# A change to a kernel

A Trainium2 kernel in raw Bass. Each change is traced through the code before it is run; then its result is given, and at the end why.

## The inputs

From the reference program:

~~~python
kernel_name = 'mk_gps_d4_gnn_r16_1f8160'
~~~

The reference program's inputs, by name, type and shape:

~~~text
x: float32 [3125, 256]
src: int32 [50000]
dst: int32 [50000]
edge_weight: float32 [50000]
L0_gnn_W: float32 [256, 256]
L0_gnn_att_src: float32 [4, 64]
L0_gnn_att_dst: float32 [4, 64]
L0_gnn_bias: float32 [256]
L0_gnn_gamma: float32 [256]
L0_gnn_beta: float32 [256]
L0_mix_w_qkv: float32 [256, 768]
L0_mix_b_qkv: float32 [768]
L0_mix_kln_g: float32 [32]
L0_mix_kln_b: float32 [32]
L0_mix_vln_g: float32 [32]
L0_mix_vln_b: float32 [32]
L0_mix_w1: float32 [256, 256]
L0_mix_b1: float32 [256]
L0_mix_w2: float32 [256, 256]
L0_mix_b2: float32 [256]
L0_ffn_gate_w: float32 [256, 8]
L0_ffn_gate_b: float32 [8]
L0_ffn_W1: float32 [8, 256, 512]
L0_ffn_b1: float32 [8, 512]
L0_ffn_W2: float32 [8, 512, 256]
L0_ffn_b2: float32 [8, 256]
L1_gnn_c1_w1: float32 [256, 256]
L1_gnn_c1_b1: float32 [256]
L1_gnn_c1_w2: float32 [256, 256]
L1_gnn_c1_b2: float32 [256]
L1_gnn_c1_g: float32 [256]
L1_gnn_c1_b: float32 [256]
L1_gnn_bn1_g: float32 [256]
L1_gnn_bn1_b: float32 [256]
L1_gnn_c2_w1: float32 [256, 256]
L1_gnn_c2_b1: float32 [256]
L1_gnn_c2_w2: float32 [256, 256]
L1_gnn_c2_b2: float32 [256]
L1_gnn_c2_g: float32 [256]
L1_gnn_c2_b: float32 [256]
L1_gnn_bn2_g: float32 [256]
L1_gnn_bn2_b: float32 [256]
L1_mix_W_qkv: float32 [256, 384]
L1_mix_W_out: float32 [128, 256]
L1_mix_b_out: float32 [256]
L1_ffn_Wg: float32 [256, 8]
L1_ffn_bg: float32 [8]
L1_ffn_bias: float32 [8]
L1_ffn_W1: float32 [8, 256, 512]
L1_ffn_b1: float32 [8, 512]
L1_ffn_W2: float32 [8, 512, 256]
L1_ffn_b2: float32 [8, 256]
L2_gnn_W: float32 [256, 256]
L2_gnn_att_src: float32 [8, 32]
L2_gnn_att_dst: float32 [8, 32]
L2_gnn_bias: float32 [256]
L2_gnn_gamma: float32 [256]
L2_gnn_beta: float32 [256]
L2_mix_W_qkv: float32 [256, 768]
L2_mix_b_qkv: float32 [768]
L2_mix_W_out: float32 [256, 256]
L2_mix_b_out: float32 [256]
L2_ffn_attention_mask: float32 [8, 1, 1, 256]
L2_ffn_wr: float32 [256, 1]
L2_ffn_br: float32 [1]
L2_ffn_w1: float32 [256, 1024]
L2_ffn_b1: float32 [1024]
L2_ffn_w2: float32 [1024, 256]
L2_ffn_b2: float32 [256]
L3_gnn_W1: float32 [256, 512]
L3_gnn_b1: float32 [512]
L3_gnn_W2: float32 [512, 512]
L3_gnn_b2: float32 [512]
L3_gnn_W3: float32 [512, 256]
L3_gnn_b3: float32 [256]
L3_mix_wq: float32 [256, 256]
L3_mix_wk: float32 [256, 256]
L3_mix_wv: float32 [256, 256]
L3_mix_wo: float32 [256, 256]
L3_mix_bo: float32 [256]
L3_mix_ln_k_g: float32 [64]
L3_mix_ln_k_b: float32 [64]
L3_mix_ln_v_g: float32 [64]
L3_mix_ln_v_b: float32 [64]
L3_ffn_Wr: float32 [256, 8]
L3_ffn_br: float32 [8]
L3_ffn_ln_g: float32 [8, 256]
L3_ffn_ln_b: float32 [8, 256]
L3_ffn_W1: float32 [8, 256, 1024]
L3_ffn_b1: float32 [8, 1024]
L3_ffn_W2: float32 [8, 1024, 256]
L3_ffn_b2: float32 [8, 256]
~~~

## The kernel

This version passes the check below. Parts that the changes do not touch are left out, as marked.

~~~python
import numpy as np
import concourse.bass as bass
from concourse import mybir
from contextlib import ExitStack
F32 = mybir.dt.float32
BF16 = mybir.dt.bfloat16
U16 = mybir.dt.uint16
I32 = mybir.dt.int32
ALU = mybir.AluOpType
ACT = mybir.ActivationFunctionType
AX = mybir.AxisListType.X
N, D, E = 3125, 256, 50000
P, T = 125, 25
CH = [(c * 500, 500) for c in range(4)] + [(2000 + c * 375, 375) for c in range(3)]
# ... lines 15 to 19 left out
        self.sems, self.value, self.steps = {}, {}, {}
# ... lines 21 to 26 left out
    def put(self, name, *key, by=1):
        v = self.value[name] = self.value.get(name, 0) + by
        assert v < 32000, name
        if key:
            self.steps[key] = (name, v)
        return self.sem(name), by
    def land(self, name, *key):
        return self.put(name, *key, by=16)
    def of(self, *key):
        name, v = self.steps.get(key, ("none", 1))
        return self.sem(name), v
    def last(self, name):
        return self.sem(name), self.value[name]
# ... lines 40 to 45 left out
    def clear(self):
        self.held = [None] * 8
    def take(self, *key, lo=0, hi=8):
        n = self.n[lo, hi] = self.n.get((lo, hi), 0) + 1
        i = lo + n % (hi - lo)
        before, self.held[i], self.where[key] = self.held[i], key, i
        return self.aps[i], before
    def of(self, *key):
        return self.aps[self.where.get(key, 0)]
# ... lines 55 to 62 left out
def bcast(v, n, k=1):
    s = list(v.shape)
    return v.unsqueeze(k).broadcast_to(s[:k] + [n] + s[k:])
def rows(v, n):
    return v.rearrange("(t p) f -> p t f", p=n)
def program(nc, inp, out):
    ctx = ExitStack()
    book = Book(lambda name: ctx.enter_context(nc.semaphore(name)))
    put, land, of, last = book.put, book.land, book.of, book.last
    arena = ctx.enter_context(nc.sbuf_tensor("arena", [128, WORDS], F32))
    banks = Banks([ctx.enter_context(nc.psum_tensor(f"bank{i}", [128, 512], F32)) for i in range(8)])
    def at(off, *dims, p=P, dt=F32):
        n = int(np.prod(dims))
        words = n if dt in (F32, I32) else (n + 1) // 2
        assert off + words <= WORDS, (off, words)
        v = arena[0:p, off:off + words]
        if dt != F32:
            v = v.bitcast(dt)
            v = v[:, 0:n]
        if len(dims) == 2:
            v = v.rearrange("p (a b) -> p a b", a=dims[0])
        elif len(dims) == 3:
            v = v.rearrange("p (a b c) -> p a b c", a=dims[0], b=dims[1])
        return v
    def dd(name, shape, dt=F32):
        return nc.dram_tensor(name, shape, dt, kind="Internal").ap()
    def vec_n(name):
        src = inp[name] if len(inp[name].shape) == 1 else inp[name].rearrange("a b -> (a b)")
        return src.partition_broadcast(P)
    def mat(src):
        return src.rearrange("(k p) f -> p k f", p=128)
    def vec_t(sp, dst, src):
        return sp.dma_start(dst, src.rearrange("(k p) -> p k", p=128), allow_slow_non_contiguous=True)
# ... lines 96 to 99 left out
    X0, XN0, S0 = 0, 6400, 12800
    K0 = 49700
    Q0 = K0 - 4500
    X = at(X0, T, D)
    XN = at(XN0, T, D)
    XT = at(S0, 2, N, p=128)
# ... lines 106 to 108 left out
    bmask32 = at(K0 + 264, 128, p=128)
# ... lines 110 to 169 left out
        for i, (t0, t1) in enumerate(HALVES):
# ... lines 171 to 190 left out
    def norm_tiles_act(e, g, src, dst):
        for i, (t0, t1) in enumerate(HALVES):
# ... lines 193 to 195 left out
            for t in range(t0, t1):
                if t % 2:
                    e.activation(dst[:, t, :], src[:, t, :], ACT.Identity, bias=rs2[:, t:t + 1],
                                 scale=rs[:, t:t + 1]).then_inc(*put("norm_s", g, "tile", t))
    def turn_pe(e, g, src, ready):
        for c, (n0, w) in enumerate(CH):
            for kk in range(2):
# ... lines 203 to 210 left out
                ins.then_inc(*put("turn_p", g, "turn", c, kk))
    def turn_dve(e, g, dst):
        for c, (n0, w) in enumerate(CH):
            e.wait_ge(*of(g, "turn", c, 0))
            e.tensor_copy(dst[:, 0, n0:n0 + w], banks.of(g, "turned", c, 0)[:, 0:w]).then_inc(
                *put("turn_v", g, "turned", c, 0))
    def turn_act(e, g, dst):
        for c, (n0, w) in enumerate(CH):
            e.wait_ge(*of(g, "turn", c, 1))
            e.activation(dst[:, 1, n0:n0 + w], banks.of(g, "turned", c, 1)[:, 0:w], ACT.Copy).then_inc(
# ... lines 221 to 229 left out
    def lin_n_pe(e, g, srcT, k, W, f, tiles, f0=0, bias=None, sem="lin_p", lo=0, hi=8):
        for t in tiles:
            ps, before = banks.take(g, "out", t, lo=lo, hi=hi)
            if before:
                e.wait_ge(*of(*before))
            odd = bias is not None and t % 2
            for kk in range(k):
                ins = e.matmul(ps[0:P, 0:f], srcT[:, kk, t * P:(t + 1) * P], W[:, kk, f0:f0 + f], start=(kk == 0),
                               stop=(kk == k - 1 and not odd))
            if odd:
                ins = e.matmul(ps[0:P, 0:f], ones[0:1, 0:P], bias, start=False, stop=True)
            ins.then_inc(*put(sem, g, "mm", t))
    def add_x_dve(e, g, t, sem):
        e.wait_ge(*of(g, "mm", t))
        e.tensor_tensor(X[:, t, :], banks.of(g, "out", t)[0:P, 0:D], X[:, t, :], ALU.add).then_inc(
# ... lines 245 to 477 stand in the diff
        due = [next(s, LATE) for s in steps]
        def upto(k):
            while due and min(due) <= k:
                i = due.index(min(due))
# ... lines 482 to 487 stand in the diff
    M3 = S0 + 27446
    m3W = [at(M3 + i * 512, 2, D, p=128) for i in range(3)]
# ... lines 490 to 496 left out
    def unit3(u):
        t, k = UNITS[u]
        v = (m3kN, m3vN)[k][:, t:t + 5, :]
        tt = m3tmp[:, u % 2 * 5:u % 2 * 5 + 5, :]
        return (v, v.rearrange("p t (h c) -> p (t h) c", c=64), tt, tt.rearrange("p t (h c) -> p (t h) c", c=64),
                m3s[u % 3][0], m3s[u % 3][1], m3prm[2 * k], m3prm[2 * k + 1])
    def l3_mix_sp(e):
        for i, name in ((1, "wkT"), (2, "wvT"), (0, "wqT")):
            e.dma_start(m3W[i], mat(inp[name])).then_inc(*land("mix_w"))
        for v, name in zip(m3prm, ("ln_k_g", "ln_k_b", "ln_v_g", "ln_v_b")):
            e.dma_start(v, vec_n("L3_mix_" + name)).then_inc(*land("mix_w"))
        e.dma_start(m3wo, mat(inp["woT"])).then_inc(*land("mix_w"))
        e.dma_start(m3bo, vec_n("L3_mix_bo")).then_inc(*land("mix_w", "m3", "loads"))
    def l3_mix_pe(e):
        g = "m3"
        yield 0
        e.wait_ge(*of(g, "centred"))
        for u in range(len(UNITS) + 1):
            if u < len(UNITS):
                t0, k = UNITS[u]
                for j in range(5):
                    yield U3 * u + 4 * j
                    lin_n_pe(e, g + "kv"[k], XT, 2, m3W[1 + k], D, (t0 + j,), sem="mix_p", **PROJ)
            if u and u % 2 == 0:
                if u == 2:
                    pair = [banks.take(g, "kvs", k, **PAIR)[0] for k in range(2)]
# ... lines 523 to 532 left out
        for ci, (n0, w) in enumerate(CH):
# ... lines 534 to 564 left out
    def l3_mix_act(e):
        g = "m3"
        def squares(u):
            v, vv, tt, tv, s2, s3, gg, bb = unit3(u)
            for t in range(UNITS[u][0], UNITS[u][0] + 5):
                if u == t == 0:
                    e.wait_ge(*of("d3a", "u", T - 1))
                e.wait_ge(*of(g + "kv"[UNITS[u][1]], "mm", t))
                e.activation((m3kN, m3vN)[UNITS[u][1]][:, t, :], banks.of(g + "kv"[UNITS[u][1]], "out", t)[0:P, 0:D],
                             ACT.Copy).then_inc(*put("mix_s", g + "kv"[UNITS[u][1]], "out", t))
            if u > 1:
                e.wait_ge(*of(g, "summed", u - 2))
            e.wait_ge(*last("mix_s"))
            e.activation(tt, v, ACT.Square).then_inc(*put("mix_s", g, "squared", u))
        def std(u):
            s2, s3 = unit3(u)[4:6]
            e.wait_ge(*of(g, "spread", u))
            e.activation(s3, s2, ACT.Sqrt).then_inc(*put("mix_s", g, "std", u))
# ... lines 583 to 585 left out
        for ci, (n0, w) in enumerate(CH):
# ... lines 587 to 602 left out
            settle(e, e.tensor_reduce(m3mean, v, AX, ALU.add), "mix_v")
            settle(e, e.tensor_scalar(m3mean, m3mean, 1.0 / 64, None, ALU.mult), "mix_v")
            settle(e, e.tensor_tensor(v, v, bcast(m3mean, 64, 2), ALU.subtract), "mix_v", "m3", "centred")
        e.tensor_tensor(X, X, bcast(m3bo, T), ALU.add).then_inc(*put("mix_v", "m3", "biased"))
    def l3_mix_dve(e):
        g = "m3"
        def spread(u):
            v, vv, tt, tv, s2, s3, gg, bb = unit3(u)
            yield U3 * u + 24
            e.wait_ge(*of(g, "squared", u))
            e.tensor_reduce(s2, tv, AX, ALU.add).then_inc(*put("heads_v", g, "summed", u))
            yield U3 * u + 25
            e.wait_ge(*last("heads_v"))
            e.tensor_scalar(s2, s2, 1.0 / 64, 1e-5, ALU.mult, ALU.add).then_inc(*put("heads_v", g, "spread", u))
        def scale(u):
            v, vv, tt, tv, s2, s3, gg, bb = unit3(u)
            yield U3 * u + 29
            e.wait_ge(*of(g, "std", u))
            e.reciprocal(s3, s3).then_inc(*put("heads_v"))
            yield U3 * u + 30
            e.wait_ge(*last("heads_v"))
            e.tensor_tensor(vv, vv, bcast(s3, 64, 2), ALU.mult).then_inc(*put("heads_v"))
            yield U3 * u + 33
            e.wait_ge(*last("heads_v"))
            e.tensor_tensor(vv, vv, bcast(gg, 20), ALU.mult).then_inc(*put("heads_v"))
            yield U3 * u + 36
            e.wait_ge(*last("heads_v"))
            e.tensor_tensor(vv, vv, bcast(bb, 20), ALU.add).then_inc(*put("heads_v", g, "headed", u))
# ... lines 631 to 636 left out
            e.scalar_tensor_tensor(out=m3kvs[:, k, :], in0=banks.of(g, "kvs", k)[:, 0:128], scalar=1.0 / N, in1=bmask64,
                                   op0=ALU.mult, op1=ALU.mult).then_inc(*put("mix_v", g, "kvs", k))
        for ci, (n0, w) in enumerate(CH):
# ... lines 640 to 655 left out
        for ci, (n0, w) in enumerate(CH):
# ... lines 657 to 677 left out
        ps, before = banks.take(g, "ctx", **HIGH)
# ... lines 679 to 685 left out
        for ci, (n0, w) in enumerate(CH):
# ... lines 687 to 713 left out
        for ci, (n0, w) in enumerate(CH):
# ... lines 715 to 730 left out
        for ci, (n0, w) in enumerate(CH):
# ... lines 732 to 742 left out
        for ci, (n0, w) in enumerate(CH):
            yield 8 * ci + 4
            e.wait_ge(*of(g, "kT", ci))
            e.tensor_reduce(m1sm[:, 4 + ci:5 + ci], m1kT[:, n0:n0 + w], AX, ALU.max).then_inc(*put("mix_v"))
        yield 60
        e.wait_ge(*last("mix_v"))
        e.tensor_reduce(m1sm[:, 0:1], m1sm[:, 4:4 + len(CH)], AX, ALU.max, negate=True).then_inc(*put("mix_v", g, "max"))
        for t0 in range(0, T, 5):
# ... lines 751 to 760 left out
        e.tensor_scalar(m1sm[:, 2:3], m1sm[:, 2:3], 32.0 ** -0.5, None, ALU.mult).then_inc(*put("mix_v"))
# ... lines 762 to 766 left out
        for ci, (n0, w) in enumerate(CH):
# ... lines 768 to 969 left out
            e.tensor_scalar(m2var[:, r], mv[:, r, 1], float(D), 1e-7, ALU.mult, ALU.add).then_inc(*put("mix_v", g, "kvar", b))
# ... lines 971 to 987 left out
            e.tensor_scalar(m2cn[:, 0:2], m2cn[:, 0:2], 1e-12, None, ALU.max).then_inc(*put("mix_v"))
# ... lines 989 to 992 left out
            e.tensor_scalar(m2cn[:, 4:6], m2cn[:, 2:4], float(N) ** -0.5, None, ALU.mult).then_inc(*put("mix_v"))
# ... lines 994 to 997 left out
                e.tensor_scalar(m2kv[:, k, :], ps[:, 0:D], m2cn[:, 4 + k:5 + k], None, ALU.mult).then_inc(*put("mix_v"))
                e.tensor_scalar(m2sk[:, k:k + 1], ps[:, D:D + 1], m2cn[:, 4 + k:5 + k], None, ALU.mult).then_inc(*put("mix_v"))
# ... lines 1000 to 1035 left out
            e.tensor_scalar(sc[:, 0:n], sc[:, 0:n], 1e-12, None, ALU.max).then_inc(*put("mix_v"))
# ... lines 1037 to 1043 left out
    def settle(e, ins, sem, *key):
        ins.then_inc(*put(sem, *key))
        e.wait_ge(*last(sem))
# ... lines 1047 to 1098 left out
        for t0 in range(0, T, 5):
# ... lines 1100 to 1119 left out
        for i, t0 in enumerate(range(0, T, 5)):
# ... lines 1121 to 1149 left out
        ps, before = banks.take(g, "logits")
# ... lines 1151 to 1165 left out
        ps, before = banks.take(g, "rows_")
# ... lines 1167 to 1246 left out
        ps = banks.of(g, "logits")[0:P, 0:200].rearrange("p (t e) -> p t e", e=8)
# ... lines 1248 to 1288 left out
        settle(e, e.scalar_tensor_tensor(out=m.R, in0=bcast(m.st, T), scalar=float(SLOTS), in1=m.R, op0=ALU.mult,
                                         op1=ALU.add), "moe_v")
# ... lines 1291 to 1297 left out
        settle(e, e.scalar_tensor_tensor(out=m.slo, in0=m.shi, scalar=-128.0, in1=m.sl, op0=ALU.mult, op1=ALU.add), "moe_v")
# ... lines 1299 to 1313 left out
        ps = banks.of(g, "rows_")
# ... lines 1315 to 1317 left out
        settle(e, e.scalar_tensor_tensor(out=m.rid, in0=ps[:, 64:128], scalar=float(P), in1=m.rno, op0=ALU.mult, op1=ALU.add),
               "moe_v")
# ... lines 1320 to 1363 left out
        for i, t0 in enumerate(range(0, T, 5)):
# ... lines 1365 to 1391 left out
        ps, before = banks.take(g, "w")
# ... lines 1393 to 1400 left out
        ps, before = banks.take(g, "wT")
# ... lines 1402 to 1405 left out
        for ci, (n0, w) in enumerate(CH):
# ... lines 1407 to 1428 left out
        for ci, (n0, w) in enumerate(CH):
# ... lines 1430 to 1446 left out
        for ci, (n0, w) in enumerate(CH):
# ... lines 1448 to 1473 left out
    KC = 416
# ... lines 1475 to 1679 left out
        settle(e, e.scalar_tensor_tensor(out=pBASE[0:P, :], in0=pTOT[0:P, :], scalar=128.0, in1=pUP[0:P, :], op0=ALU.mult,
                                         op1=ALU.add), "prep_v")
# ... lines 1682 to 1782 left out
        ps, before = banks.take("o", "rb")
# ... lines 1784 to 1791 left out
        ps, before = banks.take("o", "ends2")
# ... lines 1793 to 1858 left out
    def pass_pe(e, m, steps=None, room=None):
        upto = beside(steps)
        for k in range(KC):
            upto(k)
            ps, before = banks.take(m.g, "added", k, **(room or {}))
            if before:
                e.wait_ge(*of(*before))
            e.wait_ge(*of(m.g, "onehot", k))
            if m.heads:
                e.wait_ge(*of(m.g, "extra", k))
                e.wait_ge(*of(m.g, "weighed", k))
            else:
                e.wait_ge(*of(m.g, "rows", k))
            e.matmul(ps[0:P, 0:m.full], m.S[k % SRING], m.G[k % RING], start=True, stop=True).then_inc(
                *put("pass_p", m.g, "summed", k))
        upto(9 * KC)
    def pass_act(e, m, steps=None):
        upto = beside(steps)
        for k in range(KC):
            upto(k)
            if k >= RING:
                e.wait_ge(*of(m.g, "summed", k - RING))
            e.activation(m.G[k % RING][:, m.width:m.full], m.extra[:, k, :], ACT.Copy).then_inc(
                *put("pass_s", m.g, "extra", k))
        upto(9 * KC)
    def pass_dve(e, m, steps=None):
# ... lines 1885 to 1901 left out
        def add(k):
# ... lines 1903 to 1907 left out
            e.wait_ge(*of(m.g, "summed", k))
# ... lines 1909 to 1923 left out
    class Gat:
        def __init__(self, g, pre, H, C, eps, ng):
# ... lines 1926 to 1940 left out
            self.asad = at(S0 + 12850, 2, 200)[:, :, 0:H * T].rearrange("p a (h t) -> p a h t", t=T)
# ... lines 1942 to 1950 stand in the diff
            self.as_ = at(XN0, KC, H, p=128)
            self.ds_ = at(S0 + 6250, KC, 2 * H, p=128)
            self.F = [at(B + 4096 * i, H, 512, p=ROWS) for i in range(2)]
            self.back = at(S0 + 6250, H, KC, p=128)
# ... lines 1955 to 1962 left out
    gats = [Gat("a0", "L0_gnn", 4, 64, 1e-16, 9), Gat("a2", "L2_gnn", 8, 32, 0.0, 12)]
    def source_sp(e, a):
        e.dma_start(a.W[:, :, 0:D], mat(inp[a.pre + "_W"])).then_inc(*land("gat_w"))
        for v, name in zip(a.att, ("_att_src", "_att_dst")):
            e.dma_start(v, inp[a.pre + name].rearrange("a b -> (a b)").partition_broadcast(128)).then_inc(
                *land("gat_w", a.g, "loads"))
        e.wait_ge(*of(a.g, "ones"))
        for t0 in range(0, T, 5):
# ... lines 1971 to 1976 left out
    def source_pe(e, a):
        e.wait_ge(*of(a.g, "weights"))
        lin_n_pe(e, a.g, XT, 2, a.W, D + 2 * a.H, range(T))
    def source_act(e, a):
        for t in range(1, T, 2):
            e.wait_ge(*of(a.g, "mm", t))
            ps = banks.of(a.g, "out", t)[0:P, :]
            e.activation(a.h1[:, t, :, 0:a.C], ps[:, 0:D].rearrange("p (h c) -> p h c", c=a.C), ACT.Copy).then_inc(
                *put("gat_s"))
            e.activation(a.asad[:, :, :, t], ps[:, D:D + 2 * a.H].rearrange("p (a h) -> p a h", a=2), ACT.Copy).then_inc(
                *put("gat_s", a.g, "out", t))
    def source_dve(e, a):
        e.memset(a.h1[:, :, :, a.C], 1.0).then_inc(*put("gat_v", a.g, "ones"))
        e.wait_ge(*of(a.g, "loads"))
# ... lines 1991 to 1994 left out
        for t in range(0, T, 2):
            e.wait_ge(*of(a.g, "mm", t))
# ... lines 1997 to 2004 left out
        settle(e, e.scalar_tensor_tensor(out=a.slN, in0=a.slN, scalar=0.2, in1=a.slN, op0=ALU.mult, op1=ALU.max), "gat_v")
# ... lines 2006 to 2013 left out
    def logits_sp(e, a):
        for i in range(KC // 16):
            if i > 1:
                e.wait_ge(*of(a.g, "looked", i - 2))
            for j, src in enumerate((SLR, DLR, STR)):
                if i >= a.looks and j != 1:
# ... lines 2020 to 2027 stand in the diff
            ps, before = banks.take(a.g, "dt", q)
# ... lines 2029 to 2037 left out
        for n in range(6 * H):
# ... lines 2039 to 2042 left out
                e.wait_ge(*of(a.g, "dt", n // 6))
# ... lines 2044 to 2049 stand in the diff
            e.wait_ge(*of(a.g, "hots", i))
            for c in range(16 // per if i < a.looks else 0):
# ... lines 2052 to 2061 left out
            for c in range(H // 4):
# ... lines 2063 to 2066 left out
                for j in range(per2):
                    k = c * per2 + j
                    ins = e.matmul(ps[:, j * 6 * H:(j + 1) * 6 * H], dl[:, k * 128:(k + 1) * 128],
# ... lines 2070 to 2084 stand in the diff
            settle(e, e.tensor_tensor(a.tmp, src, a.hi[i], ALU.subtract), "logit_v")
            settle(e, e.tensor_copy(a.mid[i], a.tmp), "logit_v")
            settle(e, e.tensor_tensor(a.lo[i], a.tmp, a.mid[i], ALU.subtract), "logit_v", a.g, "parts")
        for s in range(3):
            e.tensor_copy(a.as3[s], (a.hi, a.mid, a.lo)[s][0].rearrange("p h t -> p (h t)")).then_inc(*put("logit_v"))
        e.tensor_scalar(a.big.rearrange("p (h t) -> p h t", t=T), bcast(iotaL[0:T, 0:T], H), iotaP[0:T, :], -BIG,
# ... lines 2091 to 2095 left out
        for n in range(6 * H):
            if n % 2 == 0:
# ... lines 2098 to 2103 stand in the diff
                e.wait_ge(*of(a.g, "piece", i))
                for j, v in enumerate(a.pieces[i % 2]):
# ... lines 2106 to 2130 left out
        settle(e, e.scalar_tensor_tensor(out=a.as_, in0=a.as_, scalar=0.2, in1=a.as_, op0=ALU.mult, op1=ALU.max), "logit_v")
        settle(e, e.tensor_tensor(a.ex, a.as_, a.ds_[:, :, H:2 * H], ALU.max), "logit_v", a.g, "logits")
    def largest_pe(e, a):
# ... lines 2134 to 2165 left out
        for i in range(2):
            e.wait_ge(*of(a.g, "scanned", i))
            for h in range(H):
# ... lines 2169 to 2171 left out
                for g in range(4):
                    gg = 3 - g if i else g
# ... lines 2174 to 2253 left out
    def join_dve(e, a):
        H, C = a.H, a.C
        W = H * (C + 1)
# ... lines 2257 to 2525 left out
    def l3_gnn_act(e):
        l3_mix_act(e)
        for ci, (n0, w) in enumerate(CH):
# ... lines 2529 to 2533 left out
            for oo in range(4):
                e.wait_ge(*of("d3a", "tmm", ci, oo))
                e.activation(d3hT[:, oo, n0:n0 + w], banks.of("d3a", "t", ci, oo)[:, 0:w], ACT.Tanh,
                             bias=d3b1[:, oo:oo + 1]).then_inc(*put("deg_s", "d3a", "t", ci, oo))
        scaled_act(e, "d3c", d3acc2, 512)
        for ci, (n0, w) in enumerate(CH):
            for kk in range(4):
                e.wait_ge(*of("d3c", "turn", ci, kk))
                e.activation(d3hT[:, kk, n0:n0 + w], banks.of("d3c", "h", ci, kk)[:, 0:w], ACT.Tanh,
                             bias=d3b2[:, kk:kk + 1]).then_inc(*put("deg_s", "d3c", "h", ci, kk))
        scaled_act(e, "d3e", d3acc, D)
    def l3_gnn_dve(e):
# ... lines 2546 to 2574 left out
        for t0 in range(0, T, 5):
            e.tensor_tensor(X[:, t0:t0 + 5, :], X[:, t0:t0 + 5, :], bcast(d3b3, 5), ALU.add).then_inc(*put("deg_v"))
# ... lines 2577 to 2583 left out
    def fence(e, k):
        e.drain().then_inc(book.sem("fence"), 1)
        e.wait_ge(book.sem("fence"), 4 * k)
    def tensor_program(e):
        banks.clear()
        r = rest(e, 1)
        prep_pe(e)
        fence(e, 1)
        banks.clear()
# ... lines 2593 to 2602 stand in the diff
        r = rest(e, r + 1)
        banks.clear()
        logits_pe(e, gats[0])
# ... lines 2606 to 2612 stand in the diff
        r = rest(e, r + 1)
        banks.clear()
# ... lines 2615 to 2617 left out
        banks.clear()
# ... lines 2619 to 2621 left out
        banks.clear()
        moe_pe(e, moes[1])
        norm_pe(e, "n2")
        r = rest(e, r + 1)
        banks.clear()
# ... lines 2627 to 2632 stand in the diff
        banks.clear()
        pass_pe(e, gats[1].run, l2_mix_pe(e), LOW3)
        r = rest(e, r + 1)
        banks.clear()
# ... lines 2637 to 2646 left out
        banks.clear()
        moe_pe(e, moes[2])
    def scalar_program(e):
        r = rest(e, 1)
        prep_act(e)
# ... lines 2652 to 2667 stand in the diff
        r = rest(e, r + 1)
        moe_act(e, moes[0])
# ... lines 2670 to 2674 left out
        moe_act(e, moes[1])
        norm_act(e, "n2")
# ... lines 2677 to 2683 stand in the diff
        r = rest(e, r + 1)
        join_act(e, gats[1])
# ... lines 2686 to 2694 left out
    def vector_program(e):
        consts_dve(e)
        r = rest(e, 1)
# ... lines 2698 to 2707 stand in the diff
        logits_dve(e, gats[0])
# ... lines 2709 to 2715 stand in the diff
        r = rest(e, r + 1)
# ... lines 2717 to 2723 left out
        norm_dve(e, "n2", lambda t: ("f1", "x", "done", t))
# ... lines 2725 to 2730 stand in the diff
        pass_begin_dve(e, gats[1].run)
        pass_dve(e, gats[1].run, l2_mix_dve(e))
# ... lines 2733 to 2770 left out
    def sync_program(e):
        edges_sp(e)
        r = rest(e, 1)
# ... lines 2774 to 2782 stand in the diff
        r = rest(e, r + 1)
# ... lines 2784 to 2809 left out
        for t0 in range(0, T, 5):
            e.wait_ge(*of("f3", "x", "done", t0 + 4))
            e.dma_start(rows(out, P)[:, t0:t0 + 5, :], X[:, t0:t0 + 5, :]).then_inc(*land("out"))
# ... lines 2813 to 2818 left out
    with ctx:
        block = ctx.enter_context(nc.Block())
        @block.tensor
        def _(e):
            tensor_program(e)
        @block.scalar
        def _(e):
            scalar_program(e)
        @block.vector
        def _(e):
            vector_program(e)
        @block.gpsimd
        def _(e):
            gpsimd_program(e)
        @block.sync
        def _(e):
# ... lines 2835 to 2876 left out
~~~

## The check

Each version is built for the chip and then run in the instruction-level simulator with its race detector on. The run must end, and the outputs must be finite and agree with the reference within bounds. A version can fail by a data race, a semaphore race, a deadlock, NaN or inf, wrong values, a read of memory that it has not written, or a refusal by the build. The simulator fills memory that was never written with NaN and refuses most reads of bytes that still belong to an earlier tile.

## Change 1, to the kernel above

~~~diff
--- before.py
+++ after.py
@@ -245,233 +245,6 @@
             *put(sem, g, "out", t))
     def row_of(row0, n0, w):
         return ROW[row0:row0 + T, :].rearrange("t p -> (t p)")[n0:n0 + w]
-    A0 = S0 + 6250
-    MO = A0 + 12800
-    kN, vN = at(A0, T, D), at(A0 + 6400, T, D)
-    qc = [at(A0 + i * 1000, 2, 500, p=128) for i in range(2)]
-    mixW = [at(MO + i * 512, 2, D, p=128) for i in range(3)]
-    kvs = at(MO + 2656, 2, 128, p=128)
-    UNITS = [(t, k) for t in range(0, T, 5) for k in range(2)]
-    def heads_of(heads):
-        c = D // heads
-        prm = [at(MO + 2136 + i * c, c) for i in range(4)] if c == 32 else [at(MO + 2136 + i * c, c) for i in range(4)]
-        return c, 5 * heads, prm
-    def unit_of(u, heads, tmp):
-        c, n, prm = heads_of(heads)
-        t, k = UNITS[u]
-        v = (kN, vN)[k][:, t:t + 5, :]
-        tt = tmp[:, u % 2 * 5:u % 2 * 5 + 5, :]
-        s1, s2, s3 = (at(MO + 1536 + (3 * (u % 3) + i) * n, n) for i in range(3))
-        return (v, v.rearrange("p t (h c) -> p (t h) c", c=c), tt, tt.rearrange("p t (h c) -> p (t h) c", c=c),
-                s1, s2, s3, prm[2 * k], prm[2 * k + 1])
-    def heads_dve(e, g, heads, tmp, bias=None):
-        c, n, _ = heads_of(heads)
-        def make(t0):
-            for k in range(2):
-                for t in range(t0, min(T, t0 + 5)):
-                    if bias is not None:
-                        e.wait_ge(*of(g + "kv"[k], "mm", t))
-                        e.tensor_tensor((kN, vN)[k][:, t, :], banks.of(g + "kv"[k], "out", t)[0:P, 0:D], bias[k],
-                                        ALU.add).then_inc(*put("heads_v", g + "kv"[k], "out", t))
-                    elif t % 2 == 0:
-                        e.wait_ge(*of(g + "kv"[k], "mm", t))
-                        e.tensor_copy((kN, vN)[k][:, t, :], banks.of(g + "kv"[k], "out", t)[0:P, 0:D]).then_inc(
-                            *put("heads_v", g + "kv"[k], "out", t))
-        def centre(u):
-            v, vv, tt, tv, s1, s2, s3, gg, bb = unit_of(u, heads, tmp)
-            t0, k = UNITS[u]
-            if bias is None:
-                odd = t0 + 4 if t0 % 2 else t0 + 3
-                e.wait_ge(*of(g + "kv"[k], "out", odd))
-            e.wait_ge(*last("heads_v"))
-            e.tensor_reduce(s1, vv, AX, ALU.add).then_inc(*put("heads_v"))
-            e.wait_ge(*last("heads_v"))
-            e.tensor_scalar(s1, s1, 1.0 / c, None, ALU.mult).then_inc(*put("heads_v"))
-            e.wait_ge(*last("heads_v"))
-            e.tensor_tensor(vv, vv, bcast(s1, c, 2), ALU.subtract).then_inc(*put("heads_v", g, "centred", u))
-        def spread(u):
-            v, vv, tt, tv, s1, s2, s3, gg, bb = unit_of(u, heads, tmp)
-            e.wait_ge(*of(g, "squared", u))
-            e.tensor_reduce(s2, tv, AX, ALU.add).then_inc(*put("heads_v", g, "summed", u))
-            e.wait_ge(*last("heads_v"))
-            e.tensor_scalar(s2, s2, 1.0 / c, 1e-5, ALU.mult, ALU.add).then_inc(*put("heads_v", g, "spread", u))
-        def scale(u):
-            v, vv, tt, tv, s1, s2, s3, gg, bb = unit_of(u, heads, tmp)
-            e.wait_ge(*of(g, "std", u))
-            e.reciprocal(s3, s3).then_inc(*put("heads_v"))
-            e.wait_ge(*last("heads_v"))
-            e.tensor_tensor(vv, vv, bcast(s3, c, 2), ALU.mult).then_inc(*put("heads_v"))
-            e.wait_ge(*last("heads_v"))
-            e.tensor_tensor(vv, vv, bcast(gg, n), ALU.mult).then_inc(*put("heads_v"))
-            e.wait_ge(*last("heads_v"))
-            e.tensor_tensor(vv, vv, bcast(bb, n), ALU.add).then_inc(*put("heads_v", g, "headed", u))
-        e.wait_ge(*of(g, "loads"))
-        make(0)
-        for u in range(len(UNITS) + 2):
-            if u < len(UNITS):
-                if u % 2 == 0:
-                    make(UNITS[u][0] + 5)
-                centre(u)
-            if 0 < u <= len(UNITS):
-                spread(u - 1)
-            if u > 1:
-                scale(u - 2)
-    def heads_act(e, g, heads, tmp, bias=False):
-        def make(t0):
-            for k in range(2):
-                for t in range(t0, min(T, t0 + 5)):
-                    if t % 2 and not bias:
-                        e.wait_ge(*of(g + "kv"[k], "mm", t))
-                        e.activation((kN, vN)[k][:, t, :], banks.of(g + "kv"[k], "out", t)[0:P, 0:D],
-                                     ACT.Copy).then_inc(*put("heads_s", g + "kv"[k], "out", t))
-        def squares(u):
-            v, vv, tt, tv, s1, s2, s3, gg, bb = unit_of(u, heads, tmp)
-            e.wait_ge(*of(g, "centred", u))
-            if u > 1:
-                e.wait_ge(*of(g, "summed", u - 2))
-            e.activation(tt, v, ACT.Square).then_inc(*put("heads_s", g, "squared", u))
-        def std(u):
-            v, vv, tt, tv, s1, s2, s3, gg, bb = unit_of(u, heads, tmp)
-            e.wait_ge(*of(g, "spread", u))
-            e.activation(s3, s2, ACT.Sqrt).then_inc(*put("heads_s", g, "std", u))
-        make(0)
-        for u in range(len(UNITS) + 1):
-            if u < len(UNITS):
-                if u % 2 == 0:
-                    make(UNITS[u][0] + 5)
-                squares(u)
-            if u > 0:
-                std(u - 1)
-    def heads_pe(e, g):
-        e.wait_ge(*of(g, "loads"))
-        for t0 in range(0, T, 5):
-            lin_n_pe(e, g + "k", XT, 2, mixW[1], D, range(t0, t0 + 5))
-            lin_n_pe(e, g + "v", XT, 2, mixW[2], D, range(t0, t0 + 5))
-        pair = []
-        for k in range(2):
-            ps, before = banks.take(g, "kvs", k)
-            if before:
-                e.wait_ge(*of(*before))
-            pair.append(ps)
-        for t in range(T):
-            if t % 5 == 0:
-                e.wait_ge(*of(g, "headed", 2 * (t // 5) + 1))
-            for k in range(2):
-                ins = e.matmul(pair[k][:, 0:128], kN[:, t, k * 128:(k + 1) * 128], vN[:, t, k * 128:(k + 1) * 128],
-                               start=(t == 0), stop=(t == T - 1))
-        ins.then_inc(*put("mix_p", g, "kvsum"))
-    def kvs_dve(e, g, mask):
-        e.wait_ge(*of(g, "kvsum"))
-        for k in range(2):
-            e.scalar_tensor_tensor(out=kvs[:, k, :], in0=banks.of(g, "kvs", k)[:, 0:128], scalar=1.0 / N, in1=mask,
-                                   op0=ALU.mult, op1=ALU.mult).then_inc(*put("mix_v", g, "kvs", k))
-    def queries_pe(e, g, ci, kvs_ready):
-        n0, w = CH[ci]
-        for oo in range(2):
-            ps, before = banks.take(g, "q", ci, oo)
-            if before:
-                e.wait_ge(*of(*before))
-            for kk in range(2):
-                ins = e.matmul(ps[:, 0:w], mixW[0][:, kk, oo * 128:(oo + 1) * 128], XT[:, kk, n0:n0 + w],
-                               start=(kk == 0), stop=(kk == 1))
-            ins.then_inc(*put("mix_p", g, "qmm", ci, oo))
-        if ci == 0:
-            e.wait_ge(*of(*kvs_ready))
-        for k in range(2):
-            ps, before = banks.take(g, "r", ci, k)
-            if before:
-                e.wait_ge(*of(*before))
-            e.wait_ge(*of(g, "q", ci, k))
-            e.matmul(ps[:, 0:w], kvs[:, k, :], qc[ci % 2][:, k, 0:w], start=True, stop=True).then_inc(
-                *put("mix_p", g, "rmm", ci, k))
-    def queries_act(e, g, ci, bq=None):
-        n0, w = CH[ci]
-        for oo in range(2):
-            e.wait_ge(*of(g, "qmm", ci, oo))
-            if ci == 0:
-                e.wait_ge(*of(g, "kvsum"))
-            if ci > 1:
-                e.wait_ge(*of(g, "rmm", ci - 2, 1))
-            if bq is None:
-                ins = e.activation(qc[ci % 2][:, oo, 0:w], banks.of(g, "q", ci, oo)[:, 0:w], ACT.Copy)
-            else:
-                ins = e.activation(qc[ci % 2][:, oo, 0:w], banks.of(g, "q", ci, oo)[:, 0:w], ACT.Identity,
-                                   bias=bq[:, oo:oo + 1])
-            ins.then_inc(*put("mix_s", g, "q", ci, oo))
-    M0 = S0 + 23000
-    m0w = [at(M0 + i * 512, 2, D, p=128) for i in range(2)]
-    m0b1, m0b2 = at(M0 + 1024, 2, p=128), at(M0 + 1026, D)
-    m0rc = [at(A0 + 2000 + i * 1000, 2, 500, p=128) for i in range(2)]
-    m0hc = [at(A0 + 4000 + i * 1000, 2, 500, p=128) for i in range(2)]
-    m0bk, m0bv, m0bq = at(MO + 2912, D), at(MO + 3168, D), at(MO + 3424, 2, p=128)
-    def l0_mix_sp(e):
-        for i, name in enumerate(("wq0", "wk0", "wv0")):
-            e.dma_start(mixW[i], mat(inp[name])).then_inc(*land("mix_w"))
-        for v, name in zip(heads_of(8)[2], ("kln_g", "kln_b", "vln_g", "vln_b")):
-            e.dma_start(v, vec_n("L0_mix_" + name)).then_inc(*land("mix_w"))
-        e.dma_start(m0bk, vec_n("bk0")).then_inc(*land("mix_w"))
-        e.dma_start(m0bv, vec_n("bv0")).then_inc(*land("mix_w"))
-        vec_t(e, m0bq, inp["bq0"]).then_inc(*land("mix_w"))
-        e.dma_start(m0w[0], mat(inp["L0_mix_w1"])).then_inc(*land("mix_w"))
-        e.dma_start(m0w[1], mat(inp["L0_mix_w2"])).then_inc(*land("mix_w"))
-        vec_t(e, m0b1, inp["L0_mix_b1"]).then_inc(*land("mix_w"))
-        e.dma_start(m0b2, vec_n("L0_mix_b2")).then_inc(*land("mix_w", "m0", "loads"))
-    def l0_mix_pe(e):
-        g = "m0"
-        heads_pe(e, g)
-        for ci, (n0, w) in enumerate(CH):
-            i = ci % 2
-            queries_pe(e, g, ci, (g, "kvs", 1))
-            for oo in range(2):
-                ps, before = banks.take(g, "h", ci, oo)
-                if before:
-                    e.wait_ge(*of(*before))
-                for k in range(2):
-                    e.wait_ge(*of(g, "r", ci, k))
-                    ins = e.matmul(ps[:, 0:w], m0w[0][:, k, oo * 128:(oo + 1) * 128], m0rc[i][:, k, 0:w],
-                                   start=(k == 0), stop=(k == 1))
-                ins.then_inc(*put("mix_p", g, "hmm", ci, oo))
-            for j in range(w // P):
-                t = n0 // P + j
-                ps, before = banks.take(g, "out", t)
-                if before:
-                    e.wait_ge(*of(*before))
-                for k in range(2):
-                    if j == 0:
-                        e.wait_ge(*of(g, "h", ci, k))
-                    ins = e.matmul(ps[0:P, 0:D], m0hc[i][:, k, j * P:(j + 1) * P], m0w[1][:, k, :], start=(k == 0),
-                                   stop=(k == 1))
-                ins.then_inc(*put("mix_p", g, "mm", t))
-    def l0_mix_act(e):
-        g = "m0"
-        heads_act(e, g, 8, XN, bias=True)
-        for ci, (n0, w) in enumerate(CH):
-            queries_act(e, g, ci, m0bq)
-            for oo in range(2):
-                e.wait_ge(*of(g, "hmm", ci, oo))
-                if ci > 1:
-                    e.wait_ge(*of(g, "mm", sum(CH[ci - 2]) // P - 1))
-                e.activation(m0hc[ci % 2][:, oo, 0:w], banks.of(g, "h", ci, oo)[:, 0:w], ACT.Gelu,
-                             bias=m0b1[:, oo:oo + 1]).then_inc(*put("mix_s", g, "h", ci, oo))
-    def l0_mix_dve(e):
-        g = "m0"
-        e.tensor_tensor(X, X, XN, ALU.add).then_inc(*put("mix_v"))
-        e.wait_ge(*last("mix_v"))
-        e.wait_ge(*of(g, "loads"))
-        e.tensor_tensor(X, X, bcast(m0b2, T), ALU.add).then_inc(*put("mix_v"))
-        e.wait_ge(*last("mix_v"))
-        heads_dve(e, g, 8, XN, (m0bk, m0bv))
-        kvs_dve(e, g, bmask32)
-        for ci, (n0, w) in enumerate(CH):
-            i = ci % 2
-            for k in range(2):
-                e.wait_ge(*of(g, "rmm", ci, k))
-                if ci > 1:
-                    e.wait_ge(*of(g, "hmm", ci - 2, 1))
-                e.tensor_tensor(m0rc[i][:, k, 0:w], banks.of(g, "r", ci, k)[:, 0:w], XT[:, k, n0:n0 + w],
-                                ALU.add).then_inc(*put("mix_v", g, "r", ci, k))
-            for j in range(w // P):
-                add_x_dve(e, g, n0 // P + j, "mix_v")
     LATE = 100000
     def beside(steps):
         steps = list(steps or [])
@@ -482,6 +255,195 @@
                 due[i] = next(steps[i], LATE)
         return upto
     LOW3, LOW, HIGH, SUMS, PROJ, PAIR = (dict(lo=a, hi=b) for a, b in ((0, 3), (0, 4), (4, 8), (3, 4), (4, 6), (6, 8)))
+    UNITS = [(t, k) for t in range(0, T, 5) for k in range(2)]
+    m0tmp = at(XN0 + 200, 10, D)
+    m0k, m0v = at(33600, 10, D), at(38100, 10, D)
+    m0W = [at(36160 + 512 * i, 2, D, p=128) for i in range(2)]
+    m0b = [at(40700 + 256 * i, D) for i in range(2)]
+    m0prm = [at(41212 + 32 * i, 32) for i in range(4)]
+    m0s = [[at(41340 + 80 * i + 40 * j, 40) for j in range(2)] for i in range(3)]
+    m0b2, m0mean = at(41600, D), at(41856, 16, p=128)
+    m0wq, m0w1 = at(XN0 + 5300, 2, D, p=128), at(XN0 + 5812, 2, D, p=128)
+    m0w2, m0kvs = at(37300, 2, D, p=128), at(37812, 2, 128, p=128)
+    m0bq, m0b1 = at(38068, 2, p=128), at(38070, 2, p=128)
+    m0qc = [at(8500 + i * 1000, 2, 500, p=128) for i in range(2)]
+    m0rc = [at((27576, 10500)[i], 2, 500, p=128) for i in range(2)]
+    m0hc = [at(35200 + i * 1000, 2, 500, p=128) for i in range(2)]
+    def unit0(u):
+        t, k = UNITS[u]
+        v, tt = (m0k, m0v)[k][:, t % 10:t % 10 + 5, :], m0tmp[:, u % 2 * 5:u % 2 * 5 + 5, :]
+        return (v, v.rearrange("p t (h c) -> p (t h) c", c=32), tt, tt.rearrange("p t (h c) -> p (t h) c", c=32),
+                m0s[u % 3][0], m0s[u % 3][1], m0prm[2 * k], m0prm[2 * k + 1])
+    def l0_keys_sp(e):
+        e.dma_start(m0b2, vec_n("L0_mix_b2")).then_inc(*land("mix_b", "m0", "last"))
+        for i, name in enumerate(("wk0", "wv0")):
+            e.dma_start(m0W[i], mat(inp[name])).then_inc(*land("mix_w"))
+        for v, name in zip(m0b, ("bk0", "bv0")):
+            e.dma_start(v, vec_n(name)).then_inc(*land("mix_w"))
+        for v, name in zip(m0prm, ("kln_g", "kln_b", "vln_g", "vln_b")):
+            e.dma_start(v, vec_n("L0_mix_" + name)).then_inc(*land("mix_w", "m0", "loads"))
+    def l0_queries_sp(e):
+        e.wait_ge(*of("m0", "biased"))
+        e.dma_start(m0wq, mat(inp["wq0"])).then_inc(*land("mix_q"))
+        e.dma_start(m0w1, mat(inp["L0_mix_w1"])).then_inc(*land("mix_q"))
+        e.dma_start(m0w2, mat(inp["L0_mix_w2"])).then_inc(*land("mix_q"))
+        vec_t(e, m0bq, inp["bq0"]).then_inc(*land("mix_q"))
+        vec_t(e, m0b1, inp["L0_mix_b1"]).then_inc(*land("mix_q", "m0", "more"))
+    def l0_keys_pe(e):
+        g = "m0"
+        e.wait_ge(*of(g, "weights", 1))
+        pair = [banks.take(g, "kvs", k, **PAIR) for k in range(2)]
+        for ps, before in pair:
+            if before:
+                e.wait_ge(*of(*before))
+        for u in range(len(UNITS) + 2):
+            if u < len(UNITS):
+                t0, k = UNITS[u]
+                lin_n_pe(e, g + "kv"[k], XT, 2, m0W[k], D, range(t0, t0 + 5), sem="mix_p", lo=0, hi=6)
+            if u > 2 and u % 2 == 1:
+                e.wait_ge(*of(g, "headed", u - 2))
+                for t in range(5 * (u // 2 - 1), 5 * (u // 2)):
+                    for k in range(2):
+                        ins = e.matmul(pair[k][0][:, 0:128], m0k[:, t % 10, k * 128:(k + 1) * 128],
+                                       m0v[:, t % 10, k * 128:(k + 1) * 128], start=(t == 0), stop=(t == T - 1))
+                ins.then_inc(*put("mix_p", g, "kvsum", u // 2 - 1))
+    def l0_keys_act(e):
+        g = "m0"
+        for u in range(len(UNITS) + 1):
+            if u < len(UNITS):
+                v, vv, tt, tv, s2, s3, gg, bb = unit0(u)
+                e.wait_ge(*of(g, "centred", u))
+                if u > 1:
+                    e.wait_ge(*of(g, "summed", u - 2))
+                e.activation(tt, v, ACT.Square).then_inc(*put("mix_s", g, "squared", u))
+            if u > 0:
+                s2, s3 = unit0(u - 1)[4:6]
+                e.wait_ge(*of(g, "spread", u - 1))
+                e.activation(s3, s2, ACT.Sqrt).then_inc(*put("mix_s", g, "std", u - 1))
+    def l0_begin_dve(e):
+        settle(e, e.tensor_tensor(X, X, XN, ALU.add), "mix_v")
+        e.wait_ge(*of("m0", "last"))
+        settle(e, e.tensor_tensor(X, X, bcast(m0b2, T), ALU.add), "mix_v", "m0", "biased")
+    def l0_keys_dve(e):
+        g = "m0"
+        e.wait_ge(*of(g, "loads"))
+        for i in range(2):
+            for v in (m0W[i].rearrange("p k (h c) -> p (k h) c", c=32), m0b[i].rearrange("p (h c) -> p h c", c=32)):
+                p, n = v.shape[0], v.shape[1]
+                s = m0s[0][0][:, 0:n] if p == P else m0mean[:, 0:n]
+                settle(e, e.tensor_reduce(s, v, AX, ALU.add), "mix_v")
+                settle(e, e.tensor_scalar(s, s, 1.0 / 32, None, ALU.mult), "mix_v")
+                settle(e, e.tensor_tensor(v, v, bcast(s, 32, 2), ALU.subtract), "mix_v", g, "weights", i)
+        def centre(u):
+            t0, k = UNITS[u]
+            for t in range(t0, t0 + 5):
+                e.wait_ge(*of(g + "kv"[k], "mm", t))
+                if t > 9:
+                    e.wait_ge(*of(g, "kvsum", t // 5 - 2))
+                e.tensor_tensor((m0k, m0v)[k][:, t % 10, :], banks.of(g + "kv"[k], "out", t)[0:P, 0:D], m0b[k],
+                                ALU.add).then_inc(*put("mix_v", g + "kv"[k], "out", t))
+            book.steps[g, "centred", u] = book.steps[g + "kv"[k], "out", t0 + 4]
+        def spread(u):
+            v, vv, tt, tv, s2, s3, gg, bb = unit0(u)
+            e.wait_ge(*of(g, "squared", u))
+            e.tensor_reduce(s2, tv, AX, ALU.add).then_inc(*put("mix_v", g, "summed", u))
+            e.wait_ge(*last("mix_v"))
+            e.tensor_scalar(s2, s2, 1.0 / 32, 1e-5, ALU.mult, ALU.add).then_inc(*put("mix_v", g, "spread", u))
+        def scale(u):
+            v, vv, tt, tv, s2, s3, gg, bb = unit0(u)
+            e.wait_ge(*of(g, "std", u))
+            settle(e, e.reciprocal(s3, s3), "mix_v")
+            settle(e, e.tensor_tensor(vv, vv, bcast(s3, 32, 2), ALU.mult), "mix_v")
+            settle(e, e.tensor_tensor(vv, vv, bcast(gg, 40), ALU.mult), "mix_v")
+            e.tensor_tensor(vv, vv, bcast(bb, 40), ALU.add).then_inc(*put("mix_v", g, "headed", u))
+        for u in range(len(UNITS) + 2):
+            if u < len(UNITS):
+                centre(u)
+            if 0 < u <= len(UNITS):
+                spread(u - 1)
+            if u > 1:
+                scale(u - 2)
+        e.wait_ge(*of(g, "kvsum", 4))
+        for k in range(2):
+            e.scalar_tensor_tensor(out=m0kvs[:, k, :], in0=banks.of(g, "kvs", k)[:, 0:128], scalar=1.0 / N, in1=bmask32,
+                                   op0=ALU.mult, op1=ALU.mult).then_inc(*put("mix_v", g, "kvs", k))
+    def c_0(ci):
+        return 8 + 54 * ci
+    def l0_queries_pe(e):
+        g = "m0"
+        for ci, (n0, w) in enumerate(CH):
+            i = ci % 2
+            for oo in range(2):
+                yield c_0(ci) + 2 * oo
+                if ci == 0:
+                    e.wait_ge(*of(g, "more"))
+                ps, before = banks.take(g, "q", ci, oo, **PROJ)
+                if before:
+                    e.wait_ge(*of(*before))
+                for kk in range(2):
+                    ins = e.matmul(ps[:, 0:w], m0wq[:, kk, oo * 128:(oo + 1) * 128], XT[:, kk, n0:n0 + w],
+                                   start=(kk == 0), stop=(kk == 1))
+                ins.then_inc(*put("mix_p", g, "qmm", ci, oo))
+            for k in range(2):
+                yield c_0(ci) + 8 + 2 * k
+                ps, before = banks.take(g, "r", ci, k, **PAIR)
+                if before:
+                    e.wait_ge(*of(*before))
+                e.wait_ge(*of(g, "q", ci, k))
+                e.matmul(ps[:, 0:w], m0kvs[:, k, :], m0qc[i][:, k, 0:w], start=True, stop=True).then_inc(
+                    *put("mix_p", g, "rmm", ci, k))
+            for oo in range(2):
+                yield c_0(ci) + 18 + 4 * oo
+                ps, before = banks.take(g, "h", ci, oo, **PROJ)
+                if before:
+                    e.wait_ge(*of(*before))
+                for k in range(2):
+                    e.wait_ge(*of(g, "r", ci, k))
+                    ins = e.matmul(ps[:, 0:w], m0w1[:, k, oo * 128:(oo + 1) * 128], m0rc[i][:, k, 0:w],
+                                   start=(k == 0), stop=(k == 1))
+                ins.then_inc(*put("mix_p", g, "hmm", ci, oo))
+            for j in range(w // P):
+                yield c_0(ci) + 30 + 4 * j
+                t = n0 // P + j
+                ps, before = banks.take(g, "out", t, **PROJ)
+                if before:
+                    e.wait_ge(*of(*before))
+                for k in range(2):
+                    if j == 0:
+                        e.wait_ge(*of(g, "h", ci, k))
+                    ins = e.matmul(ps[0:P, 0:D], m0hc[i][:, k, j * P:(j + 1) * P], m0w2[:, k, :], start=(k == 0),
+                                   stop=(k == 1))
+                ins.then_inc(*put("mix_p", g, "mm", t))
+    def l0_queries_act(e):
+        g = "m0"
+        for ci, (n0, w) in enumerate(CH):
+            for oo in range(2):
+                yield c_0(ci) + 3 + 2 * oo
+                e.wait_ge(*of(g, "qmm", ci, oo))
+                if ci > 1:
+                    e.wait_ge(*of(g, "rmm", ci - 2, 1))
+                e.activation(m0qc[ci % 2][:, oo, 0:w], banks.of(g, "q", ci, oo)[:, 0:w], ACT.Identity,
+                             bias=m0bq[:, oo:oo + 1]).then_inc(*put("mix_s", g, "q", ci, oo))
+            for oo in range(2):
+                yield c_0(ci) + 21 + 4 * oo
+                e.wait_ge(*of(g, "hmm", ci, oo))
+                if ci > 1:
+                    e.wait_ge(*of(g, "mm", sum(CH[ci - 2]) // P - 1))
+                e.activation(m0hc[ci % 2][:, oo, 0:w], banks.of(g, "h", ci, oo)[:, 0:w], ACT.Gelu,
+                             bias=m0b1[:, oo:oo + 1]).then_inc(*put("mix_s", g, "h", ci, oo))
+    def l0_queries_dve(e):
+        g = "m0"
+        for ci, (n0, w) in enumerate(CH):
+            for k in range(2):
+                yield c_0(ci) + 11 + 2 * k
+                e.wait_ge(*of(g, "rmm", ci, k))
+                if ci > 1:
+                    e.wait_ge(*of(g, "hmm", ci - 2, 1))
+                e.tensor_tensor(m0rc[ci % 2][:, k, 0:w], banks.of(g, "r", ci, k)[:, 0:w], XT[:, k, n0:n0 + w],
+                                ALU.add).then_inc(*put("mix_v", g, "r", ci, k))
+            for j in range(w // P):
+                yield c_0(ci) + 32 + 4 * j
+                add_x_dve(e, g, n0 // P + j, "mix_v")
     m3kN, m3vN = at(XN0, T, D), at(S0 + 12650, T, D)
     m3tmp, m3wo = at(S0 + 20074, 10, D), at(S0 + 22634, 2, D, p=128)
     m3rc = [at(S0 + 23410 + i * 1000, 2, 500, p=128) for i in range(2)]
@@ -1942,9 +1904,9 @@
             o += 1024
             assert o <= 28600
             B = 28600
-            self.dt = at(XN0 + KC * H, 6 * H, P, p=T, dt=BF16)
-            self.as3 = [at(44744 + 100 * j, H * T, dt=BF16) for j in range(3)]
-            self.big = at(45044, H * T, p=T, dt=BF16)
+            self.dt = at(XN0 + (2800 if H == 4 else KC * H), 6 * H, P, p=T, dt=BF16)
+            self.as3 = [at(44800 + 100 * j, H * T, dt=BF16) for j in range(3)]
+            self.big = at(45100, H * T, p=T, dt=BF16)
             self.adx = at(B, 6 * H, KC, p=P, dt=BF16)
             self.pieces = [[at(38600 + 3072 * i + 1024 * j, 2048, p=(P, P, T)[j], dt=BF16) for j in range(3)]
                            for i in range(2)]
@@ -2020,8 +1982,8 @@
                     continue
                 e.dma_start(a.pieces[i % 2][j], src.rearrange("r j -> (r j)")[i * 2048:(i + 1) * 2048].partition_broadcast(
                     (P, P, T)[j])).then_inc(*land("logit_p%d" % (i % 2), a.g, "piece", i))
-    def logits_pe(e, a):
-        H, HT = a.H, a.H * T
+    def spread_pe(e, a):
+        H = a.H
         e.wait_ge(*of(a.g, "parts"))
         n = 0
         for q in range(6 * H // 6):
@@ -2044,6 +2006,8 @@
             e.matmul(ps[0:P, 0:KC], a.dt[:, n, :], eTK, start=True, stop=True).then_inc(*put("logit_p", a.g, "adxmm", n))
         e.wait_ge(*of(a.g, "adx", 6 * H - 1))
         e.wait_ge(*of(a.g, "adx", 6 * H - 2))
+    def logits_pe(e, a):
+        H, HT = a.H, a.H * T
         per = 512 // HT - (1 if H == 4 else 0)
         for i in range(KC // 16):
             sl, dl, st = a.pieces[i % 2]
@@ -2070,15 +2034,15 @@
                                    a.adx[:, :, i * 16 + k], start=True, stop=True)
                 ins.then_inc(*put("logit_p", a.g, "dsmm", i, c))
             book.steps[a.g, "looked", i] = book.steps[a.g, "dsmm", i, H // 4 - 1]
-    def logits_act(e, a):
+    def spread_act(e, a):
         H = a.H
         for n in range(6 * H):
             if n % 2:
                 e.wait_ge(*of(a.g, "adxmm", n))
                 e.activation(a.adx[:, n, :], banks.of(a.g, "adx", n)[0:P, 0:KC], ACT.Copy).then_inc(
                     *put("logit_s", a.g, "adx", n))
-    def logits_dve(e, a):
-        H, HT = a.H, a.H * T
+    def spread_dve(e, a):
+        H = a.H
         settle(e, e.tensor_copy(pIDB2[:, 0:P], ident[0:P, 0:P]), "logit_v")
         for i, src in enumerate((a.asN, a.adN, a.slN)):
             settle(e, e.tensor_copy(a.hi[i], src), "logit_v")
@@ -2098,6 +2062,8 @@
                 e.wait_ge(*of(a.g, "adxmm", n))
                 e.tensor_copy(a.adx[:, n, :], banks.of(a.g, "adx", n)[0:P, 0:KC]).then_inc(
                     *put("logit_v", a.g, "adx", n))
+    def logits_dve(e, a):
+        H, HT = a.H, a.H * T
         per = 512 // HT - (1 if H == 4 else 0)
         def hots(i):
             if i < KC // 16:
@@ -2593,10 +2559,9 @@
         norm_pe(e, "n0")
         fence(e, 2)
         banks.clear()
-        l0_mix_pe(e)
-        fence(e, 3)
-        banks.clear()
         source_pe(e, gats[0])
+        spread_pe(e, gats[0])
+        l0_keys_pe(e)
         r = rest(e, r + 1)
         banks.clear()
         order_pe(e)
@@ -2606,7 +2571,7 @@
         largest_pe(e, gats[0])
         r = rest(e, r + 1)
         banks.clear()
-        pass_pe(e, gats[0].run)
+        pass_pe(e, gats[0].run, [l0_queries_pe(e)], LOW)
         r = rest(e, r + 1)
         banks.clear()
         norm_pe(e, "n0f")
@@ -2627,6 +2592,7 @@
         source_pe(e, gats[1])
         r = rest(e, r + 1)
         banks.clear()
+        spread_pe(e, gats[1])
         logits_pe(e, gats[1])
         largest_pe(e, gats[1])
         r = rest(e, r + 1)
@@ -2652,16 +2618,15 @@
         fence(e, 1)
         norm_act(e, "n0")
         fence(e, 2)
-        l0_mix_act(e)
-        fence(e, 3)
         source_act(e, gats[0])
+        spread_act(e, gats[0])
+        l0_keys_act(e)
         r = rest(e, r + 1)
         order_act(e)
         r = rest(e, r + 1)
-        logits_act(e, gats[0])
         largest_act(e, gats[0])
         r = rest(e, r + 1)
-        pass_act(e, gats[0].run)
+        pass_act(e, gats[0].run, [l0_queries_act(e)])
         r = rest(e, r + 1)
         join_act(e, gats[0])
         norm_act(e, "n0f")
@@ -2677,7 +2642,7 @@
         r = rest(e, r + 1)
         source_act(e, gats[1])
         r = rest(e, r + 1)
-        logits_act(e, gats[1])
+        spread_act(e, gats[1])
         largest_act(e, gats[1])
         r = rest(e, r + 1)
         pass_act(e, gats[1].run, l2_mix_act(e))
@@ -2698,10 +2663,11 @@
         prep_dve(e)
         fence(e, 1)
         norm_dve(e, "n0")
+        l0_begin_dve(e)
         fence(e, 2)
-        l0_mix_dve(e)
-        fence(e, 3)
         source_dve(e, gats[0])
+        spread_dve(e, gats[0])
+        l0_keys_dve(e)
         r = rest(e, r + 1)
         order_dve(e)
         r = rest(e, r + 1)
@@ -2709,7 +2675,7 @@
         largest_dve(e, gats[0])
         r = rest(e, r + 1)
         pass_begin_dve(e, gats[0].run)
-        pass_dve(e, gats[0].run)
+        pass_dve(e, gats[0].run, [l0_queries_dve(e)])
         r = rest(e, r + 1)
         join_dve(e, gats[0])
         norm_dve(e, "n0f", lambda t: ("a0", "joined", t // 5))
@@ -2725,6 +2691,7 @@
         r = rest(e, r + 1)
         source_dve(e, gats[1])
         r = rest(e, r + 1)
+        spread_dve(e, gats[1])
         logits_dve(e, gats[1])
         largest_dve(e, gats[1])
         r = rest(e, r + 1)
@@ -2774,9 +2741,9 @@
         prep_sp(e)
         clear_sp(e)
         fence(e, 1)
-        l0_mix_sp(e)
+        l0_keys_sp(e)
+        l0_queries_sp(e)
         fence(e, 2)
-        fence(e, 3)
         source_sp(e, gats[0])
         r = rest(e, r + 1)
         order_sp(e)
~~~

### Trace

1. The hunks in order.
 - Old `l0_mix_*`, `heads_*`, `queries_*` and `kvs_dve` are removed.
 - New `m0*` buffers are added in the old XN range and at 27576 to 41872. `l0_keys_*`, `l0_begin_dve`, `l0_queries_*` and `c_0` are added, on `mix_v`, `mix_s`, `mix_p`, `mix_w`, `mix_b`, `mix_q`.
 - `Gat`: `dt` moves to `XN0 + 2800` for H=4; `as3` and `big` move up 56 words.
 - `logits_*` is split into `spread_*` and `logits_*`.
 - Programs: source, spread and keys now form one phase for gat 0; the queries run beside the gat 0 pass in banks 4 to 7; fence 3 goes; `l0_begin_dve` and both SP loads sit between fence 1 and fence 2.

2. Address sums, in words. `m0tmp` is 6600 to 9160. `dt` holds 24*125 bf16 = 1500 words, 9200 to 10700. `adx` is 28600 + 4992 = 33592, below `m0k` at 33600 to 36160. `m0W` is 36160 to 37184, `m0w2` 37300 to 37812, `m0kvs` to 38068, biases to 38072, `m0v` 38100 to 40660, `m0b` 40700 to 41212, `m0prm` to 41340, `m0s` to 41580, `m0b2` 41600 to 41856, `m0mean` to 41872. For H=8, `big` is 45100 + 100 = 45200 = Q0. Nothing here collides within its own phase. `pieces` (38600 to 44744) cover `m0v` only after a `rest`. What the order phase and the pass rings occupy is left out.

3. Does the key pipeline lock? PE at u=3 projects unit 3, then waits `headed 1`, and matmuls t 0 to 4 into banks 6 and 7. DVE at u=3 runs centre(3), spread(2), scale(1), which gives `headed 1`. DVE centre(4) has t=10 and waits `kvsum 0`, which PE posts at u=3. At u=5 PE waits `headed 3`, and DVE gives it at its u=5 after centre(5), whose projections PE issued first. The last trip, u=11, waits `headed 9`, covers t 20 to 24 and posts `kvsum 4`, matching the final wait. No cycle.

4. Are the slots reused safely? Slot t%10 is rewritten only after `kvsum t//5-2`, so PE has read it. `tt` has two slots, and `summed u-2` guards ACT. `s2`/`s3` have three: DVE scale(u-3) waited `std u-3`, and its settled use of `s3` precedes the `spread u` on which ACT waits. `m0s[0][0]`, borrowed for the weight means, is settled before spread(0). The same-engine chains wait through `settle` or `last`; the Trainium skill's VectorE page says that the automatic DRAIN after each op does not make read-after-write safe. These close.

5. Banks without a `clear` between source, spread and keys. `take` returns the old key, and `of(*before)` names the evacuation. "out" and "adx" are posted by their copies; PE waits "dt" in its own loop, so that key exists as well. The kvs pair holds 6 and 7 while projections rotate in 0 to 5, so the two accumulation groups own their banks. Closed.

6. Queries beside the pass. `c_0` runs 8, 62, ..., 332; the last DVE step is 332 + 32 + 8 = 372, below KC = 416. For ci=0: q on PE at 8 and 10, ACT at 11 and 13, r on PE at 16 and 18, DVE at 19 and 21, h on PE at 26 and 30, ACT at 29 and 33, out on PE at 38 to 50, DVE at 40 to 52. Each consumer index lies above its producer's. PROJ alternates two banks: out0 waits h0, out2 at 46 waits the add at 40. The pass uses LOW, banks 0 to 3, disjoint from PROJ and PAIR. `m0bq` and `m0b1` reach ACT behind `qmm`, which follows "more". The body of `pass_dve` is left out; nothing printed closes a cycle.

7. Semaphore values. `mix_w` collects 8 DMAs and "loads" is the last, 128. `mix_q` collects 5 and "more" is 80. Only full totals are waited on, as the Trainium skill's DMA page demands, since part of a count does not tell which bytes landed. No increment from another engine joins these streams in the printed lines.

8. The SP loads into XN. `l0_queries_sp` says `e.wait_ge(*of("m0", "biased"))`, then loads `m0wq` to 11700 to 12212 and `m0w1` to 12212 to 12724. XN is 6400 to 12800, so these bytes belong to normalised tiles 20 to 24. Who still reads XN then? DVE reads it in `tensor_tensor(X, X, XN, ALU.add)`, settled before "biased": closed for DVE.

9. PE reads XN too, since `norm_pe` turns it into XT. `turn_pe` runs `for c ...: for kk in range(2):` and posts `put("turn_p", g, "turn", c, kk)`. The last turns are (6,0), then (6,1). Chunk 6 is rows 2750 to 3124, tiles 22 to 24; kk=1 is taken as columns 128 to 255. Those reads cover words 12160 to 12288, 12416 to 12544 and 12672 to 12800, which overlap `m0wq` and `m0w1`.

10. Is (6,1) ordered before "biased"? `turn_dve` waits `of(g, "turn", c, 0)` only; (6,1) is waited by `turn_act` through `of(g, "turn", c, 1)`. DVE then runs `l0_begin_dve`, whose waits are on `mix_v` and on the DMA `("m0", "last")`. Neither PE's (6,1) nor ACT's copy of it enters that chain. `turn_p` at the value of (6,0) says nothing about (6,1), issued afterwards. SP waits on "biased" alone and reaches `fence(e, 2)` only after issuing the loads. Before the change DVE's `X += XN` stood behind fence 2, and no load between fences 1 and 2 targeted XN.

11. Could something else order it? The bodies of `norm_dve` and `norm_pe` are left out, so an extra wait there on kk=1, or a source other than XN, cannot be excluded. The printed split (DVE kk=0, ACT kk=1) and `X += XN` after the norm suggest neither. In time the two adds over 6400 elements put the DMA well after the turn, so data would likely be right; a happens-before detector does not credit that.

12. The X update itself: does it overtake ACT's reads of X in `norm_tiles_act`? PE's turn of chunk 6 must wait for odd tiles from `norm_s`, and DVE is behind (6,0), so ACT's tile reads and XN writes come first. Closed, as far as the hidden `ready` waits go.

13. Weighing. Pipelines, banks and semaphore totals hold. What moves before the order phase (`eTK`, `adx`, `as3` and `big` surviving) rests on left-out lines. The one unordered pair in the printed lines is the DMA into words 11700 to 12724 against PE's turn (6,1) of XN; it holds on every schedule for a detector that looks for ordering. The forecast is a data race.

Verdict before the run: it fails with a data race (chance of passing: 32 in 100).

### Result

The version failed with a data race.

~~~text
RaceCondition: Single-core race (core 0)
WRITE(arena) without proper synchronization with prior op READ(arena) which is PE instruction #1658, but this WRITE is only synchronized with PE instructions through #1657. The current op is SDMA packets on HWDGE queue of SP (qSPDynamicHW) engines 0,1,2,3,4,5,6,7,8,9,10,11,12,13,14,15 (#38 on engine 0).
Prior Instruction I-2195 :  PE Matmult wait:S[turn_s]>=3 out=[dt.float32@bank6_set:[[512, 128], [1, 125]]] in=[dt.float32@arena_set+49700:[[51200, 125], [1, 125]], dt.float32@arena_set+12160:[[51200, 125], [1, 128]]] start_tensor_calc=True stop_tensor_calc=True is_transpose=True tile_size=(128, 128) tile_position=(0, 0) 
Current Instruction I-96024 :  SP DMACopy wait:S[mix_v]>=2 out=[dt.float32@arena_set+11700:[[51200, 128], [256, 2], [1, 256]]] in=[dt.float32@wq0_set:[[256, 128], [32768, 2], [1, 256]]] queue=qSPDynamicHW mode=Copy oob_is_err=True cce_op=AluOpType.bypass single_packet=False ant_dge_precooked=True  update:S[mix_q]+=16
~~~

## Trying a fix

Steps 8 to 10 found this fault. The DMA into `arena` from 11700 is `m0wq`, behind `mix_v` 2; PE #1658, reading from 12160, is turn (6,1). SP needs PE's completion before both XN loads, and `fence(e, 2)` supplies it without assuming a norm key.

~~~diff
--- before.py
+++ after.py
@@ -2743,6 +2743,6 @@
         fence(e, 1)
         l0_keys_sp(e)
+        fence(e, 2)
         l0_queries_sp(e)
-        fence(e, 2)
         source_sp(e, gats[0])
         r = rest(e, r + 1)
~~~

PE drains after its norm before it adds to the fence, and SP now waits for that before issuing `m0wq` and `m0w1`, so turn (6,1) is ordered for both. No engine waits on the query loads before the fence, so no cycle arises, and the totals stay at 128 and 80. The remaining risk is a hidden overlap of the early spread, key or query buffers with left-out order or pass buffers. A pass is more likely than not. Chance of passing: 70 in 100.

The patched version passed the check.

The run confirms that ordering the loads behind `fence(e, 2)` removes the race, with no further fault in the simulator; the patched version was not run on a chip. The patch cures the fault but adds more order than needed: all five query loads now wait for four engines' drains, and give up their place before the fence. A wait in `l0_queries_sp` on PE's last turn would be the narrower mend.

## Why change 1 failed

The rule is in the Trainium skill's overview page: engines run in parallel and are ordered only through semaphores, so a wait on DVE's count orders PE only as far as DVE had waited for PE, directly or through another engine. Before the change, fence 2 stood between PE's turns of XN and the old mixer's reuse of XN as scratch in `heads_act(e, g, 8, XN, bias=True)`.

On a chip the hazard is real, but two full-width adds precede "biased", so actual corruption is unclear and was not run.

The trace in hindsight. Step 10 decided it, with step 9 giving the bytes.

One side step is false. Step 4 says "`m0s[0][0]`, borrowed for the weight means"; `m0s[0][0][:, 0:n] if p == P else m0mean` gives it to the two biases (125 partitions), while the weights (128) use `m0mean`.

Step 11's doubt about a hidden wait is settled: none ordered this pair. Step 12 rested on left-out lines of the norm, and step 13's remark on `eTK`, `adx`, `as3` and `big` on left-out lines outside the norm; the patched version's pass settles those for the simulator.

To carry over. When a load issued ahead of a fence is given a buffer still in use, list every engine that reads or writes the old bytes and check that the load's wait covers each one's last access, especially where two engines each wait on only half of a producer's steps.
